# A change to a kernel

A Trainium2 kernel in Tile for eight cores. Each change is traced through the code before it is run; then its result is given, and at the end why.

## The inputs

From the reference program:

~~~python
kernel_name = 'mk_decoder_preln_d1_seqx_r8_3c7f6a'
~~~

The reference program's inputs, by name, type and shape, before any split over the cores:

~~~text
x: bfloat16 [64, 128, 128]
ctx_1024: bfloat16 [64, 77, 128]
L0_attn_Wq: bfloat16 [128, 128]
L0_attn_bq: bfloat16 [128]
L0_attn_Wk: bfloat16 [128, 128]
L0_attn_bk: bfloat16 [128]
L0_attn_Wv: bfloat16 [128, 128]
L0_attn_bv: bfloat16 [128]
L0_attn_Wo: bfloat16 [128, 128]
L0_attn_bo: bfloat16 [128]
L0_xattn_Wq: bfloat16 [16, 128, 8]
L0_xattn_bq: bfloat16 [16, 8]
L0_xattn_Wk: bfloat16 [16, 128, 8]
L0_xattn_bk: bfloat16 [16, 8]
L0_xattn_Wv: bfloat16 [16, 128, 8]
L0_xattn_bv: bfloat16 [16, 8]
L0_xattn_Wo: bfloat16 [128, 128]
L0_xattn_bo: bfloat16 [128]
L0_ffn_router_w: bfloat16 [128, 8]
L0_ffn_up_w: bfloat16 [7, 128, 512]
L0_ffn_gate_w: bfloat16 [7, 128, 512]
L0_ffn_down_w: bfloat16 [7, 512, 128]
L0_ffn_shared_up_w: bfloat16 [128, 512]
L0_ffn_shared_gate_w: bfloat16 [128, 512]
L0_ffn_shared_down_w: bfloat16 [512, 128]
~~~

## The kernel

This version passes the check below.

~~~python
import numpy as np
import ml_dtypes
import concourse.bass as bass
from concourse import mybir
from concourse.libnrt import get_dma_mask_from_physical, logical_to_physical_core_id, PhysicalAddress
BF = mybir.dt.bfloat16
F32 = mybir.dt.float32
ACT = mybir.ActivationFunctionType
OP = mybir.AluOpType
AX = mybir.AxisListType
PSUM = bass.MemoryType.PSUM
ALL = ("core_a", "core_b", "hbm")
NB, S, D, H, DH, T = 8, 128, 128, 16, 8, 77
NE, HID = 8, 512
SCALE = DH ** -0.5
def input_shard_spec():
    return {"x": (ALL, None, None), "ctx_1024": (ALL, None, None)}
def _consts():
    p = np.arange(128)
    d = p % 8
    ident = np.eye(128, dtype=np.float32)
    rot_t = np.zeros((128, 128), np.float32)
    for e in range(128):
        if e % 8 < 4:
            rot_t[e + 4, e] = -1.0
        else:
            rot_t[e - 4, e] = 1.0
    ones_m = np.zeros((128, 4, 32), np.float32)
    for j in range(4):
        ones_m[:, j, 8 * j:8 * j + 8] = 1.0
    ones_row = np.ones((128, 256), np.float32)
    cb = np.concatenate([ident, rot_t, ones_m.reshape(128, 128), ones_row], 1).astype(ml_dtypes.bfloat16)
    inv = 1.0 / 10000.0 ** ((d % 4).astype(np.float32) / 4.0)
    ang = inv[:, None].astype(np.float32) * np.arange(128, dtype=np.float32)[None, :]
    hm = np.stack([(p % 32) // 8 == j for j in range(4)], 1).astype(np.float32)
    cf = np.concatenate([np.cos(ang), np.sin(ang), hm], 1).astype(np.float32)
    return cb, cf
def kernel(tc, ins, outs):
    nc = tc.nc
    out = outs[0]
    cb_np, cf_np = _consts()
    cb_d = nc.inline_tensor(cb_np, name="cst_b")
    cf_d = nc.inline_tensor(cf_np, name="cst_f")
    from contextlib import ExitStack
    with ExitStack() as es:
        cp = es.enter_context(tc.tile_pool(name="const", bufs=1))
        wk = es.enter_context(tc.tile_pool(name="work", bufs=2))
        x_sb = cp.tile([128, NB, D], BF, name="x_sb")
        xr = ins["x"][:, :, :].rearrange("b s d -> s b d")
        cb = cp.tile([128, 640], BF, name="cb")
        cf = cp.tile([128, 260], F32, name="cf")
        wq = cp.tile([128, 4, 128], BF, name="wq")
        brow = cp.tile([1, 8, 128], BF, name="brow")
        ctx_sb = cp.tile([T, NB, D], BF, name="ctx_sb")
        xw = cp.tile([128, 4, 128], BF, name="xw")
        rw = cp.tile([128, NE], BF, name="rw")
        upw = cp.tile([128, NE, HID], BF, name="upw")
        gtw = cp.tile([128, NE, HID], BF, name="gtw")
        dnw = cp.tile([128, NE, 4, D], BF, name="dnw")
        def row(eng, i, ap):
            eng.dma_start(brow[:, i], ap.rearrange("(o d) -> o d", o=1))
        nc.sync.dma_start(x_sb[:, 0:2], xr[:, 0:2])
        nc.scalar.dma_start(cb[:], cb_d[:, :])
        nc.sync.dma_start(wq[:, 0], ins["L0_attn_Wq"][:, :])
        nc.scalar.dma_start(x_sb[:, 2:8], xr[:, 2:8])
        nc.sync.dma_start(wq[:, 1], ins["L0_attn_Wk"][:, :])
        nc.scalar.preload_act_table_set("natural_log_exp_and_others")
        nc.scalar.dma_start(ctx_sb[:], ins["ctx_1024"][:, :, :].rearrange("b s d -> s b d"))
        row(nc.sync, 0, ins["L0_attn_bq"][:])
        row(nc.sync, 1, ins["L0_attn_bk"][:])
        nc.sync.dma_start(cf[:], cf_d[:, :])
        row(nc.sync, 5, ins["L0_xattn_bk"][:, :].rearrange("h k -> (h k)"))
        nc.sync.dma_start(wq[:, 2], ins["L0_attn_Wv"][:, :])
        nc.sync.dma_start(wq[:, 3], ins["L0_attn_Wo"][:, :])
        row(nc.sync, 2, ins["L0_attn_bv"][:])
        row(nc.sync, 3, ins["L0_attn_bo"][:])
        for i, n in enumerate(["Wk", "Wv", "Wq"]):
            nc.gpsimd.dma_start(xw[:, (i + 1) % 3].rearrange("d (h k) -> d h k", h=H), ins["L0_xattn_" + n][:, :, :].rearrange("h d k -> d h k"))
        for i, n in ((4, "bq"), (6, "bv")):
            row(nc.sync, i, ins["L0_xattn_" + n][:, :].rearrange("h k -> (h k)"))
        row(nc.sync, 7, ins["L0_xattn_bo"][:])
        nc.sync.dma_start(xw[:, 3], ins["L0_xattn_Wo"][:, :])
        nc.sync.dma_start(rw[:], ins["L0_ffn_router_w"][:, :])
        nc.sync.dma_start(gtw[:, 7], ins["L0_ffn_shared_gate_w"][:, :])
        nc.sync.dma_start(upw[:, 7], ins["L0_ffn_shared_up_w"][:, :])
        nc.sync.dma_start(dnw[:, 7], ins["L0_ffn_shared_down_w"][:, :].rearrange("(c h) d -> h c d", h=128))
        nc.sync.dma_start(gtw[:, 0:7], ins["L0_ffn_gate_w"][:, :, :].rearrange("e d h -> d e h"))
        nc.sync.dma_start(upw[:, 0:7], ins["L0_ffn_up_w"][:, :, :].rearrange("e d h -> d e h"))
        for e in range(7):
            nc.sync.dma_start(dnw[:, e], ins["L0_ffn_down_w"][e, :, :].rearrange("(c h) d -> h c d", h=128))
        ident, rot2, ones_r = cb[:, 0:128], cb[:, 0:256], cb[:, 384:512]
        rot_t = cb[:, 128:256]
        csT, hm = cf[:, 0:256].rearrange("p (z s) -> p z s", z=2), cf[:, 256:260]
        ones256 = cb[:, 384:640]
        wT = cp.tile([128, 6, 128], BF, name="wT")
        bcol = cp.tile([128, 8], F32, name="bcol")
        bcb = cp.tile([128, 6], BF, name="bcb")
        crow = cp.tile([128, 2, 128], BF, name="crow")
        rrow = cp.tile([128, 4, 128], BF, name="rrow")
        nc.vector.memset(crow[:], 0.0)
        nc.vector.memset(rrow[:], 0.0)
        x1 = cp.tile([128, NB, D], F32, name="x1")
        x2 = cp.tile([128, NB, D], F32, name="x2")
        yT = cp.tile([128, 3, NB * S], BF, name="yT")
        vm = cp.tile([128, NB, H, 9], BF, name="vm")
        kT = cp.tile([128, NB * S], BF, name="kT")
        qbd = cp.tile([128, 2, 4, NB * S], BF, name="qbd")
        ctxT = cp.tile([128, NB * T], BF, name="ctxT")
        kxT = cp.tile([128, NB * T], BF, name="kxT")
        vx = cp.tile([T, NB, H, 9], BF, name="vx")
        warm = cp.tile([128, 128], BF, name="warm")
        nc.vector.memset(warm[:], 0.0)
        eps = cp.tile([128, 1], F32, name="eps")
        nc.vector.memset(eps[:], 1e-5)
        nc.vector.memset(vm[:, :, :, 8:9], 1.0)
        nc.vector.memset(vx[:, :, :, 8:9], 1.0)
        stage = cp.tile([128, 8, NB * D], BF, name="stage")
        with tc.tile_pool(name="pt", bufs=2, space=PSUM) as pt, tc.tile_pool(name="spool", bufs=2, space=PSUM) as spool, \
                tc.tile_pool(name="opool", bufs=1, space=PSUM) as opool, tc.tile_pool(name="fpool", bufs=1, space=PSUM) as fpool, tc.tile_pool(name="ppool", bufs=8) as ppool:
            one11 = cb[0:1, 384:385]
            def bias_cols(ps, lo, idx):
                for i, bi in enumerate(idx):
                    nc.tensor.matmul(ps[:, lo + i:lo + i + 1], brow[:, bi], one11, start=True, stop=True)
            def wprep_qk():
                wps = pt.tile([128, 512], F32, name="wps", tag="pt")
                nc.tensor.matmul(wps[:, 0:256], wq[:, 0], rot2, start=True, stop=True)
                nc.tensor.matmul(wps[:, 256:512], wq[:, 1], rot2, start=True, stop=True)
                bps = pt.tile([128, 512], F32, name="bps", tag="pt")
                bias_cols(bps, 0, [0, 1])
                fill(6)
                nc.vector.tensor_copy(bcb[:, 0:2], bps[:, 0:2])
                nc.vector.tensor_copy(wT[:, 0:4].rearrange("p a b -> p (a b)"), wps[:])
                for w in range(2):
                    nc.tensor.matmul(bps[0:1, 128 + 128 * w:256 + 128 * w], bcb[:, w:w + 1], rot_t, start=True, stop=True)
                nc.scalar.copy(rrow[0:1, 2:4].rearrange("p a b -> p (a b)"), brow[:, 0:2].rearrange("p a b -> p (a b)"))
                nc.scalar.copy(rrow[0:1, 0:2].rearrange("p a b -> p (a b)"), bps[0:1, 128:384])
            fpt = fpool.tile([128, 512], F32, name="fp")
            wtile = fpt[:, 384:512]
            def fill(n):
                for i in range(n):
                    nc.tensor.matmul(wtile, warm[:], warm[:], start=True, stop=True)
            def wprep_vo():
                wps = pt.tile([128, 512], F32, name="wps2", tag="pt")
                nc.tensor.matmul(wps[:, 0:128], wq[:, 2], ident, start=True, stop=True)
                nc.tensor.matmul(wps[:, 128:256], wq[:, 3], ident, start=True, stop=True)
                nc.scalar.copy(wT[:, 4:6].rearrange("p a b -> p (a b)"), wps[:, 0:256])
            def wprep_x():
                bps = pt.tile([128, 512], F32, name="bps2", tag="pt")
                bias_cols(bps, 0, [4, 2, 6])
                nc.vector.tensor_copy(bcol[:, 4:5], bps[:, 0:1])
                nc.vector.tensor_copy(bcb[:, 4:6], bps[:, 1:3])
                nc.tensor.matmul(bps[0:1, 128:256], bcb[:, 4:5], wT[:, 5], start=True, stop=True)
                nc.tensor.matmul(bps[0:1, 256:384], bcb[:, 5:6], xw[:, 3], start=True, stop=True)
                nc.vector.tensor_tensor(crow[0:1, 0], bps[0:1, 128:256], brow[:, 3], op=OP.add)
                nc.vector.tensor_tensor(crow[0:1, 1], bps[0:1, 256:384], brow[:, 7], op=OP.add)
            def ln_stats(src, ps, fin=True):
                n = 2 * len(ps)
                mv = wk.tile([128, 6, 2], F32, name="mv", bufs=6)
                st = wk.tile([128, 6, 6], F32, name="st", bufs=4)
                for i in range(n):
                    nc.vector.bn_stats(st[:, i], src[:, 2 * ps[0] + i])
                for i in range(n):
                    nc.vector.bn_aggr(mv[:, i], st[:, i])
                rstd = wk.tile([128, 6], F32, name="rstd", bufs=6)
                if fin:
                    ln_rstd(mv, rstd, n)
                return mv, rstd
            def ln_rstd(mv, rstd, n=2):
                lv = wk.tile([128, 6], F32, name="lv", bufs=4)
                nc.scalar.activation(lv[:, 0:n], mv[:, 0:n, 1], ACT.Ln, bias=eps[:])
                nc.scalar.activation(rstd[:, 0:n], lv[:, 0:n], ACT.Exp, scale=-0.5)
            def ln_y(src, p, mv, rstd, o, eng, y=None):
                if y is None:
                    y = wk.tile([128, 2, D], BF, name="y", bufs=4)
                if eng == "pool":
                    nm = wk.tile([128, 2], F32, name="nm", bufs=4)
                    nc.gpsimd.tensor_scalar(nm[:], mv[:, o:o + 2, 0], -1.0, 1.0, op0=OP.mult, op1=OP.mult)
                for i in range(2):
                    if eng == "pool":
                        nc.gpsimd.tensor_scalar(y[:, i], src[:, 2 * p + i], nm[:, i:i + 1], rstd[:, o + i:o + i + 1], op0=OP.add, op1=OP.mult)
                    else:
                        nc.vector.tensor_scalar(y[:, i], src[:, 2 * p + i], mv[:, o + i, 0:1], rstd[:, o + i:o + i + 1], op0=OP.subtract, op1=OP.mult)
                return y
            def ln_tp(y):
                tp = pt.tile([128, 512], BF, name="tp", tag="pt")
                for i in range(2):
                    nc.tensor.transpose(tp[:, i * 128:(i + 1) * 128], y[:, i], ident)
                return tp
            def ln_t(y, p, ph, eng):
                tp = ln_tp(y)
                (nc.scalar.copy if eng == "act" else nc.vector.tensor_copy)(yT[:, ph, p * 256:(p + 1) * 256], tp[:, 0:256])
            def masks(ph, p, qr, npool):
                for j in range(4):
                    qo = qbd[:, ph, j, p * 256:(p + 1) * 256]
                    if j < npool:
                        nc.gpsimd.tensor_scalar(qo, qr[:], hm[:, j:j + 1], 1.0, op0=OP.mult, op1=OP.mult)
                    else:
                        nc.vector.tensor_scalar(qo, qr[:], hm[:, j:j + 1], None, op0=OP.mult)
            def proj(p, w):
                ps = slice(p * 256, (p + 1) * 256)
                qp = pt.tile([128, 2, 256], F32, name="qp", tag="pt")
                for z in range(2):
                    nc.tensor.matmul(qp[:, z], rrow[:, w if z else 2 + w], ones256, start=True, stop=False)
                    nc.tensor.matmul(qp[:, z], wT[:, 2 * w + z], yT[:, 0, ps], start=False, stop=True)
                return qp
            def rope(p, w, qp):
                tt = wk.tile([128, 2, 256], BF, name="tt", bufs=4)
                nc.vector.tensor_tensor(tt[:].rearrange("p z (b s) -> p z b s", b=2), qp[:].rearrange("p z (b s) -> p z b s", b=2),
                                        csT.unsqueeze(2).to_broadcast([128, 2, 2, 128]), op=OP.mult)
                if w == 0:
                    qr = wk.tile([128, 256], BF, name="qr", bufs=3)
                    nc.vector.tensor_tensor(qr[:], tt[:, 0], tt[:, 1], op=OP.add)
                    masks(0, p, qr, 0)
                else:
                    nc.vector.tensor_tensor(kT[:, p * 256:(p + 1) * 256], tt[:, 0], tt[:, 1], op=OP.add)
            def prep_v(p):
                vp = pt.tile([128, 2, 128], F32, name="vp", tag="pt")
                for i in range(2):
                    nc.tensor.matmul(vp[:, i], yT[:, 0, (2 * p + i) * 128:(2 * p + i + 1) * 128], wT[:, 4], start=True, stop=True)
                nc.scalar.copy(vm[:, 2 * p:2 * p + 2, :, 0:8].rearrange("p b h d -> p (b h) d"), vp[:].rearrange("p b (h d) -> p (b h) d", h=H))
            def xproj(p):
                qp = pt.tile([128, 256], F32, name="xqp", tag="pt")
                nc.tensor.matmul(qp[:], xw[:, 0], yT[:, 1, p * 256:(p + 1) * 256], start=True, stop=True)
                qr = wk.tile([128, 256], BF, name="qr", bufs=3)
                nc.vector.tensor_scalar(qr[:], qp[:], bcol[:, 4:5], None, op0=OP.add)
                masks(1, p, qr, 0)
            def ctx_t():
                tp = spool.tile([128, 2, 4, 128], F32, name="sp")
                tb = tp[:].rearrange("p a h q -> p (a h q)").bitcast(BF).rearrange("p (a q) -> p a q", a=2)
                for b in range(NB):
                    nc.tensor.transpose(tb[:, b // 4, (b % 4) * 80:(b % 4) * 80 + T], ctx_sb[:, b], ident[0:T, 0:T])
                for g in range(2):
                    nc.scalar.copy(ctxT[:, g * 4 * T:(g + 1) * 4 * T].rearrange("p (b t) -> p b t", b=4),
                                   tb[:, g, 0:320].rearrange("p (b t) -> p b t", b=4)[:, :, 0:T])
            def ctx_k():
                n4 = 4 * T
                kp = spool.tile([128, 2, 4, 128], F32, name="sp")
                kf = kp[:].rearrange("p a h q -> p a (h q)")
                bias_cols(kf[:, 0], 400, [5])
                nc.scalar.copy(bcol[:, 5:6], kf[:, 0, 400:401])
                for g in range(2):
                    nc.tensor.matmul(kf[:, g, 0:n4], xw[:, 1], ctxT[:, g * n4:(g + 1) * n4], start=True, stop=True)
                nc.scalar.activation(kxT[:].rearrange("p (g n) -> p g n", g=2), kf[:, :, 0:n4], ACT.Identity, bias=bcol[:, 5:6])
            def ctx_v():
                vp = spool.tile([128, 2, 4, 128], F32, name="sp")
                for b in range(NB):
                    nc.tensor.matmul(vp[0:T, b // 4, b % 4], ctxT[:, b * T:(b + 1) * T], xw[:, 2], start=True, stop=True)
                nc.scalar.copy(vx[:, :, :, 0:8].rearrange("p b h d -> p (b h) d"), vp[0:T].rearrange("p g b (h d) -> p (g b h) d", h=H))
            cfg = [(kT, vm, 128, x_sb, x1), (kxT, vx, T, x1, x2)]
            pbs, sps, fps = {}, {}, {}
            def score(t, k):
                ph, p = divmod(t, 4)
                kt, nk = cfg[ph][0], cfg[ph][2]
                b = 2 * p + k // 2
                sp = sps[t, k] = spool.tile([128, 2, 4, 128], F32, name="sp")
                for gg in range(2):
                    g = 2 * (k % 2) + gg
                    nc.tensor.matmul(sp[0:nk, gg], kt[32 * g:32 * g + 32, b * nk:(b + 1) * nk],
                                     qbd[32 * g:32 * g + 32, ph, :, b * 128:(b + 1) * 128], start=True, stop=True)
            def expo(t, k):
                ph, p = divmod(t, 4)
                nk = cfg[ph][2]
                if k % 2 == 0:
                    pbs[t, k // 2] = ppool.tile([128, H, 128], BF, name="pb")
                sp = sps.pop((t, k))
                pq = pbs[t, k // 2][0:nk, 8 * (k % 2):8 * (k % 2) + 8]
                nc.scalar.activation(pq.rearrange("p h q -> p (h q)"), sp[0:nk].rearrange("p a h q -> p (a h q)"), ACT.Exp, scale=SCALE)
                if ph == 0:
                    nc.gpsimd.affine_select(pq, pq, pattern=[[0, 8], [1, 128]], compare_op=OP.is_ge, fill=0.0, base=0, channel_multiplier=-1)
            def av(t, bi):
                ph, p = divmod(t, 4)
                vt, nk = cfg[ph][1:3]
                if bi == 0:
                    fps[t, 0] = opool.tile([128, 2, H, 9], F32, name="ol")
                pb = pbs.pop((t, bi))
                for h in range(H):
                    nc.tensor.matmul(fps[t, 0][:, bi, h], pb[0:nk, h], vt[:, 2 * p + bi, h], start=True, stop=True)
            def norm(t):
                ol = fps.pop((t, 0))
                rl = wk.tile([128, 2, H], F32, name="rl", bufs=3)
                nc.vector.reciprocal(rl[:], ol[:, :, :, 8])
                on = fps[t, 1] = wk.tile([128, 2, H, 8], BF, name="on", bufs=3)
                nc.vector.tensor_tensor(on[:], ol[:, :, :, 0:8], rl[:].unsqueeze(3).to_broadcast([128, 2, H, 8]), op=OP.mult)
            def otr(t):
                on = fps.pop((t, 1))
                fp = fps[t, 2] = fpt
                tp = fp[:, 0:128].bitcast(BF)
                for bi in range(2):
                    nc.tensor.transpose(tp[:, bi * 128:(bi + 1) * 128], on[:, bi].rearrange("p h d -> p (h d)"), ident)
                oT = fps[t, 3] = wk.tile([128, 256], BF, name="oT", bufs=3)
                nc.vector.tensor_copy(oT[:], tp[:, 0:256])
            def wout(t):
                ph, p = divmod(t, 4)
                fp, oT = fps.pop((t, 2)), fps.pop((t, 3))
                wo = wT[:, 5] if ph == 0 else xw[:, 3]
                res, dst = cfg[ph][3:]
                yp = fp[:, 128:384].rearrange("p (b d) -> p b d", b=2)
                for bi in range(2):
                    nc.tensor.matmul(yp[:, bi], ones_r, crow[:, ph], start=True, stop=False)
                    nc.tensor.matmul(yp[:, bi], oT[:, bi * 128:(bi + 1) * 128], wo, start=False, stop=True)
                nc.vector.tensor_tensor(dst[:, 2 * p:2 * p + 2], yp, res[:, 2 * p:2 * p + 2], op=OP.add)
            E_ = mybir.EngineType
            with tc.manual_schedule(engines={E_.PE, E_.Activation, E_.DVE, E_.Pool}):
                fill(34)
                mv0, rs0 = ln_stats(x_sb, [0])
                wprep_qk()
                fill(12)
                y0 = ln_y(x_sb, 0, mv0, rs0, 0, "dve")
                ln_t(y0, 0, 0, "act")
                mv3, rs3 = ln_stats(x_sb, [1, 2, 3])
                fill(4)
                ys = {q: ln_y(x_sb, q, mv3, rs3, 2 * q - 2, "pool") for q in (1, 2, 3)}
                qp = proj(0, 0)
                kp = proj(0, 1)
                rope(0, 0, qp)
                rope(0, 1, kp)
                ctx_t()
                ln_t(ys.pop(1), 1, 0, "act")
                wprep_vo()
                ctx_k()
                prep_v(0)
                fill(4)
                ctx_v()
                prep_v(1)
                score(0, 0)
                wprep_x()
                lnx = {}
                FILL = [4, 3, 3, 2, 0, 0, 0, 0]
                for t in range(8):
                    p = t + 1
                    expo(t, 0)
                    score(t, 1)
                    if p < 4:
                        if p > 1:
                            prep_v(p)
                        qp = proj(p, 0)
                        rope(p, 0, qp)
                    if t > 0:
                        av(t - 1, 0)
                    if 2 <= t < 6:
                        lnx[t - 2] = ln_stats(x1, [t - 2], False)
                    fill(FILL[t])
                    expo(t, 1)
                    score(t, 2)
                    if 2 <= t < 6:
                        ln_rstd(*lnx[t - 2])
                    if p < 4:
                        kp = proj(p, 1)
                        rope(p, 1, kp)
                    if t > 0:
                        av(t - 1, 1)
                        norm(t - 1)
                    if 3 <= t < 7:
                        xproj(t - 3)
                    if 2 <= t < 6:
                        ys[t - 2] = ln_y(x1, t - 2, lnx[t - 2][0], lnx[t - 2][1], 0, "dve" if t == 2 else "pool")
                    fill(FILL[t])
                    expo(t, 2)
                    score(t, 3)
                    if t < 2:
                        tpl = ln_tp(ys.pop(t + 2))
                    fill(FILL[t])
                    if t > 2:
                        otr(t - 1)
                    expo(t, 3)
                    if t < 2:
                        nc.scalar.copy(yT[:, 0, (t + 2) * 256:(t + 3) * 256], tpl[:, 0:256])
                    if t < 7:
                        score(t + 1, 0)
                    if t in (1, 2):
                        otr(t - 1)
                    if t > 0:
                        wout(t - 1)
                    if 2 <= t < 6:
                        ln_t(ys.pop(t - 2), t - 2, 1, "dve")
                    if t >= 4:
                        nc.gpsimd.memset(stage[:, 2 * t - 8:2 * t - 6].rearrange("p r f -> p (r f)").bitcast(F32), 0.0)
                av(7, 0)
                av(7, 1)
                norm(7)
                otr(7)
                wout(7)
            def layernorm(src, p, ph, y):
                mv, rstd = ln_stats(src, [p])
                ln_y(src, p, mv, rstd, 0, "dve", y)
                ln_t(y, p, ph, "dve")
            yx = cp.tile([128, NE, NB * S], BF, name="yx")
            for g in range(2):
                y = wk.tile([128, 4, D], BF, name="y4")
                layernorm(x2, 2 * g, 2, y[:, 0:2])
                layernorm(x2, 2 * g + 1, 2, y[:, 2:4])
                gs = slice(g * 512, (g + 1) * 512)
                lp = pt.tile([128, 4, NE], F32, name="lp", tag="pt")
                for i in range(4):
                    b = g * 4 + i
                    nc.tensor.matmul(lp[:, i], yT[:, 2, b * 128:(b + 1) * 128], rw[:], start=True, stop=True)
                mx = wk.tile([128, 4], F32, name="mx")
                nc.vector.tensor_reduce(mx[:], lp[:], axis=AX.X, op=OP.max)
                lm = wk.tile([128, 4, NE], F32, name="lm")
                nc.vector.tensor_tensor(lm[:], lp[:], mx[:].unsqueeze(2).to_broadcast([128, 4, NE]), op=OP.subtract)
                ex = wk.tile([128, 4, NE], F32, name="ex")
                nc.scalar.activation(ex[:], lm[:], ACT.Exp)
                sm = wk.tile([128, 4], F32, name="sm")
                nc.vector.tensor_reduce(sm[:], ex[:], axis=AX.X, op=OP.add)
                pr = wk.tile([128, 4], F32, name="pr")
                nc.vector.reciprocal(pr[:], sm[:])
                oh = wk.tile([128, 4, NE], F32, name="oh")
                nc.vector.tensor_single_scalar(oh[:], lm[:], 0.0, op=OP.is_ge)
                mk = wk.tile([128, 4, NE], F32, name="mk")
                nc.vector.tensor_tensor(mk[:], oh[:], pr[:].unsqueeze(2).to_broadcast([128, 4, NE]), op=OP.mult)
                for e in range(7):
                    ys = wk.tile([128, 4, D], BF, name="ys")
                    for i in range(4):
                        nc.gpsimd.tensor_scalar(ys[:, i], y[:, i], mk[:, i, e:e + 1], 2.0, op0=OP.mult, op1=OP.mult)
                    tp = pt.tile([128, 512], BF, name="tp", tag="pt")
                    for i in range(4):
                        nc.tensor.transpose(tp[:, i * 128:(i + 1) * 128], ys[:, i], ident)
                    nc.vector.tensor_copy(yx[:, e, gs], tp[:])
        fin = cp.tile([128, NB, D], BF, name="fin")
        with tc.tile_pool(name="pg", bufs=2, space=PSUM) as pg, tc.tile_pool(name="pa", bufs=1, space=PSUM) as pa, tc.tile_pool(name="hp", bufs=6) as hp:
            for g in range(2):
                gs = slice(g * 512, (g + 1) * 512)
                acc = pa.tile([128, 4, 128], F32, name=f"acc{g}")
                order = [7, 0, 1, 2, 3, 4, 5, 6]
                for n, e in enumerate(order):
                    hs = []
                    for c in range(4):
                        gp = pg.tile([128, 512], F32, name="gp")
                        up = pg.tile([128, 512], F32, name="up")
                        nc.tensor.matmul(gp[:], gtw[:, e, c * 128:(c + 1) * 128], yT[:, 2, gs], start=True, stop=True)
                        nc.tensor.matmul(up[:], upw[:, e, c * 128:(c + 1) * 128], (yT[:, 2] if e == 7 else yx[:, e])[:, gs], start=True, stop=True)
                        sg = hp.tile([128, 512], BF, name="sg")
                        nc.scalar.activation(sg[:], gp[:], ACT.Silu)
                        hd = hp.tile([128, 512], BF, name="hd")
                        nc.vector.tensor_tensor(hd[:], up[:], sg[:], op=OP.mult)
                        hs.append(hd)
                    for i in range(4):
                        for c in range(4):
                            nc.tensor.matmul(acc[:, i], hs[c][:, i * 128:(i + 1) * 128], dnw[:, e, c], start=(n == 0 and c == 0 and i == 0), stop=(n == 7 and c == 3), skip_group_check=True)
                nc.vector.tensor_tensor(fin[:, g * 4:(g + 1) * 4], acc[:], x2[:, g * 4:(g + 1) * 4], op=OP.add)
        with tc.collective(replica_groups=[list(range(8))], shared_outs=[stage[:]], sems=1) as cc:
            (recv,) = cc.sems
            for arm in tc.SwitchCoreId([mybir.EngineType.Pool], n=128):
                rank = arm.logical % 8
                base = arm.logical - rank
                tgt = logical_to_physical_core_id(base, arm.node_id_4)
                if rank == 0:
                    tot = 0
                    for r in range(1, 8):
                        src = logical_to_physical_core_id(base + r, arm.node_id_4)
                        tot += bin(get_dma_mask_from_physical(src, tgt)).count("1")
                    cc.wait_entry_barrier(synchronizes=[stage[:]])
                    cc.wait_inc(recv, tot, acquire=[stage[:]])
                else:
                    ta = PhysicalAddress.from_phys(tgt)
                    cc.remote_dma(stage[:, rank], fin[:].rearrange("p b d -> p (b d)"), remote_sem=recv, pid=ta.pnc, routing_id=ta.rid,
                                  dma_engine_mask=get_dma_mask_from_physical(int(arm) % 128, tgt))
        ov = out[:, :, :].rearrange("(r b) s d -> s r b d", r=8)
        nc.sync.dma_start(ov[:, 0], fin[:])
        nc.sync.dma_start(ov[:, 1:8], stage[:, 1:8].rearrange("p r (b d) -> p r b d", b=NB))
~~~

## The check

Each version is built for the chip and then run in the instruction-level simulator with its race detector on. The run must end, and the outputs must be finite and agree with the reference within bounds. A version can fail by a data race, a semaphore race, a deadlock, NaN or inf, wrong values, a read of memory that it has not written, or a refusal by the build. The simulator fills memory that was never written with NaN and refuses most reads of bytes that still belong to an earlier tile. Tile gives a tile its slot at its first write; tiles of one tag take their slots in the order in which the code first writes them, while other ready work may be reordered; a deadlock over slots is found when the kernel is built. The race detector takes semaphore waits and drains, with what follows from them, as order. Queue order serves between TensorE's matmuls and transposes, except in the row-tile case below; on another engine it does not order a compute instruction's write after an earlier compute instruction's read, whatever the distance. It also counts as data races, when nothing orders them, two engines on one PSUM bank and 32-partition quadrant, reads included; two matmuls from different row tiles of one tiling mode into one bank and quadrant; and two Pool instructions in which different Q7 cores both read or both write the same 16 partitions, the cores being counted from each operand's start partition. A wait on an engine's compute instruction covers its earlier compute instructions. Most reads of SBUF or PSUM bytes last written under another tensor's name are refused, padding included.

## Change 1, to the kernel above

~~~diff
--- before.py
+++ after.py
@@ -5,6 +5,7 @@
 from concourse.libnrt import get_dma_mask_from_physical, logical_to_physical_core_id, PhysicalAddress
 BF = mybir.dt.bfloat16
 F32 = mybir.dt.float32
+I32 = mybir.dt.int32
 ACT = mybir.ActivationFunctionType
 OP = mybir.AluOpType
 AX = mybir.AxisListType
@@ -12,6 +13,8 @@
 ALL = ("core_a", "core_b", "hbm")
 NB, S, D, H, DH, T = 8, 128, 128, 16, 8, 77
 NE, HID = 8, 512
+RW = 132
+NOV = 7
 SCALE = DH ** -0.5
 def input_shard_spec():
     return {"x": (ALL, None, None), "ctx_1024": (ALL, None, None)}
@@ -25,22 +28,33 @@
             rot_t[e + 4, e] = -1.0
         else:
             rot_t[e - 4, e] = 1.0
-    ones_m = np.zeros((128, 4, 32), np.float32)
-    for j in range(4):
-        ones_m[:, j, 8 * j:8 * j + 8] = 1.0
     ones_row = np.ones((128, 256), np.float32)
-    cb = np.concatenate([ident, rot_t, ones_m.reshape(128, 128), ones_row], 1).astype(ml_dtypes.bfloat16)
+    tri = np.triu(np.ones((128, 128), np.float32), 1)
+    cb = np.concatenate([ident, rot_t, tri, ones_row], 1).astype(ml_dtypes.bfloat16)
     inv = 1.0 / 10000.0 ** ((d % 4).astype(np.float32) / 4.0)
     ang = inv[:, None].astype(np.float32) * np.arange(128, dtype=np.float32)[None, :]
     hm = np.stack([(p % 32) // 8 == j for j in range(4)], 1).astype(np.float32)
     cf = np.concatenate([np.cos(ang), np.sin(ang), hm], 1).astype(np.float32)
-    return cb, cf
+    e8, s7 = np.arange(8.0), np.arange(7.0)
+    rows = [1024 * e8, 8 - e8,
+            np.tile(128 * (s7 + 1), (7, 1)).ravel(),
+            (np.arange(7)[None, :] <= np.arange(6)[:, None]).ravel() * 1.0,
+            np.repeat(s7, 6),
+            128 * (1 + s7)]
+    row = np.concatenate(rows)
+    cr = np.concatenate([np.tile(row, (128, 1)), p[:, None] + 128.0 * e8[None, :]], 1).astype(np.float32)
+    ci = np.tile(np.arange(1024, dtype=np.float16), (128, 1))
+    return cb, cf, cr, ci
 def kernel(tc, ins, outs):
     nc = tc.nc
     out = outs[0]
-    cb_np, cf_np = _consts()
+    cb_np, cf_np, cr_np, ci_np = _consts()
+    NR = cr_np.shape[1]
     cb_d = nc.inline_tensor(cb_np, name="cst_b")
     cf_d = nc.inline_tensor(cf_np, name="cst_f")
+    cr_d = nc.inline_tensor(cr_np, name="cst_r")
+    ci_d = nc.inline_tensor(ci_np, name="cst_i")
+    disp = nc.dram_tensor("disp", [NE * 1024, RW], BF)
     from contextlib import ExitStack
     with ExitStack() as es:
         cp = es.enter_context(tc.tile_pool(name="const", bufs=1))
@@ -81,6 +95,12 @@
         row(nc.sync, 7, ins["L0_xattn_bo"][:])
         nc.sync.dma_start(xw[:, 3], ins["L0_xattn_Wo"][:, :])
         nc.sync.dma_start(rw[:], ins["L0_ffn_router_w"][:, :])
+        cr = cp.tile([128, NR], F32, name="cr")
+        nc.sync.dma_start(cr[:], cr_d[:, :])
+        zz = cp.tile([128, 14 * RW], BF, name="zz")
+        nc.gpsimd.memset(zz[:], 0.0)
+        for i in range(4):
+            nc.sync.dma_start(disp[i * 1792:(i + 1) * 1792, :].rearrange("(p j) c -> p (j c)", p=128), zz[:])
         nc.sync.dma_start(gtw[:, 7], ins["L0_ffn_shared_gate_w"][:, :])
         nc.sync.dma_start(upw[:, 7], ins["L0_ffn_shared_up_w"][:, :])
         nc.sync.dma_start(dnw[:, 7], ins["L0_ffn_shared_down_w"][:, :].rearrange("(c h) d -> h c d", h=128))
@@ -88,8 +108,12 @@
         nc.sync.dma_start(upw[:, 0:7], ins["L0_ffn_up_w"][:, :, :].rearrange("e d h -> d e h"))
         for e in range(7):
             nc.sync.dma_start(dnw[:, e], ins["L0_ffn_down_w"][e, :, :].rearrange("(c h) d -> h c d", h=128))
+        ci = cp.tile([128, 1024], mybir.dt.float16, name="ci")
+        nc.sync.dma_start(ci[:], ci_d[:, :])
         ident, rot2, ones_r = cb[:, 0:128], cb[:, 0:256], cb[:, 384:512]
-        rot_t = cb[:, 128:256]
+        rot_t, tri = cb[:, 128:256], cb[:, 256:384]
+        offs = np.cumsum([0, 8, 8, 49, 42, 42, 7, 8])
+        c_reg, c_ramp, c_thr, c_le, c_s, c_row, c_tok = [cr[:, offs[i]:offs[i + 1]] for i in range(7)]
         csT, hm = cf[:, 0:256].rearrange("p (z s) -> p z s", z=2), cf[:, 256:260]
         ones256 = cb[:, 384:640]
         wT = cp.tile([128, 6, 128], BF, name="wT")
@@ -184,7 +208,7 @@
             def ln_tp(y):
                 tp = pt.tile([128, 512], BF, name="tp", tag="pt")
                 for i in range(2):
-                    nc.tensor.transpose(tp[:, i * 128:(i + 1) * 128], y[:, i], ident)
+                    nc.tensor.transpose(tp[:, i * 128:(i + 1) * 128], y[:, i, 0:D], ident)
                 return tp
             def ln_t(y, p, ph, eng):
                 tp = ln_tp(y)
@@ -299,6 +323,51 @@
                     nc.tensor.matmul(yp[:, bi], ones_r, crow[:, ph], start=True, stop=False)
                     nc.tensor.matmul(yp[:, bi], oT[:, bi * 128:(bi + 1) * 128], wo, start=False, stop=True)
                 nc.vector.tensor_tensor(dst[:, 2 * p:2 * p + 2], yp, res[:, 2 * p:2 * p + 2], op=OP.add)
+            oh = cp.tile([128, NB, NE], BF, name="oh")
+            yext = []
+            for p in range(4):
+                ye_ = cp.tile([128, 2, RW], BF, name=f"yext{p}")
+                nc.gpsimd.tensor_copy(ye_[:].bitcast(F32)[:, :, 65:66], c_tok[:, 2 * p:2 * p + 2].unsqueeze(2))
+                yext.append(ye_)
+            scat = []
+            def router(p):
+                lp = pt.tile([128, 2, 2, NE], F32, name="lp", tag="pt")
+                for i in range(2):
+                    b = 2 * p + i
+                    nc.tensor.matmul(lp[:, 0, i], yT[:, 2, b * 128:(b + 1) * 128], rw[:], start=True, stop=True)
+                mx = wk.tile([128, 2], F32, name="mx")
+                nc.vector.tensor_reduce(mx[:], lp[:, 0], axis=AX.X, op=OP.max)
+                lm = wk.tile([128, 2, NE], F32, name="lm")
+                nc.vector.tensor_tensor(lm[:], lp[:, 0], mx[:].unsqueeze(2).to_broadcast([128, 2, NE]), op=OP.subtract)
+                ex = wk.tile([128, 2, NE], F32, name="ex")
+                nc.scalar.activation(ex[:], lm[:], ACT.Exp)
+                rr = wk.tile([128, 2, NE], F32, name="rr")
+                nc.vector.scalar_tensor_tensor(rr[:], lm[:], 0.0, c_ramp.unsqueeze(1).to_broadcast([128, 2, NE]), op0=OP.is_ge, op1=OP.mult)
+                m2 = wk.tile([128, 2], F32, name="m2")
+                nc.vector.tensor_reduce(m2[:], rr[:], axis=AX.X, op=OP.max)
+                ohp = oh[:, 2 * p:2 * p + 2]
+                nc.vector.tensor_tensor(ohp, rr[:], m2[:].unsqueeze(2).to_broadcast([128, 2, NE]), op=OP.is_equal)
+                sm = wk.tile([128, 2], F32, name="sm")
+                nc.vector.tensor_reduce(sm[:], ex[:], axis=AX.X, op=OP.add)
+                pr = wk.tile([128, 2], F32, name="pr")
+                nc.vector.reciprocal(pr[:], sm[:])
+                nc.vector.tensor_single_scalar(yext[p][:].bitcast(F32)[:, :, 64], pr[:], 2.0, op=OP.mult)
+                nprev = 2 * p
+                pos = lp[:, 1]
+                nc.tensor.matmul(pos.rearrange("p i e -> p (i e)"), tri, ohp.rearrange("p i e -> p (i e)"), start=True, stop=False, skip_group_check=True)
+                for j in range(nprev):
+                    nc.tensor.matmul(pos, ones_r, oh[:, j:j + 1].to_broadcast([128, 2, NE]), start=False, stop=False, skip_group_check=True)
+                nc.tensor.matmul(pos[:, 1], ones_r, oh[:, nprev], start=False, stop=True, skip_group_check=True)
+                ps = wk.tile([128, 2, NE], F32, name="ps")
+                nc.vector.tensor_tensor(ps[:], pos, c_reg.unsqueeze(1).to_broadcast([128, 2, NE]), op=OP.add)
+                nc.vector.tensor_tensor(ps[:], ps[:], ohp, op=OP.mult)
+                sl = wk.tile([128, 2], I32, name="sl")
+                with nc.allow_low_precision("row indices below 8192 are exact"):
+                    nc.vector.tensor_reduce(sl[:], ps[:], axis=AX.X, op=OP.add)
+                for i in range(2):
+                    ins_ = nc.gpsimd.indirect_dma_start(out=disp[:, :], out_offset=bass.IndirectOffsetOnAxis(ap=sl[:, i:i + 1], axis=0),
+                                                        in_=yext[p][:, i], in_offset=None)
+                    scat.append(ins_)
             E_ = mybir.EngineType
             with tc.manual_schedule(engines={E_.PE, E_.Activation, E_.DVE, E_.Pool}):
                 fill(34)
@@ -337,12 +406,13 @@
                         rope(p, 0, qp)
                     if t > 0:
                         av(t - 1, 0)
-                    if 2 <= t < 6:
-                        lnx[t - 2] = ln_stats(x1, [t - 2], False)
+                    if t >= 2:
+                        src, q = (x1, t - 2) if t < 6 else (x2, t - 6)
+                        lnx[t - 2] = ln_stats(src, [q], False)
                     fill(FILL[t])
                     expo(t, 1)
                     score(t, 2)
-                    if 2 <= t < 6:
+                    if t >= 2:
                         ln_rstd(*lnx[t - 2])
                     if p < 4:
                         kp = proj(p, 1)
@@ -352,8 +422,11 @@
                         norm(t - 1)
                     if 3 <= t < 7:
                         xproj(t - 3)
-                    if 2 <= t < 6:
-                        ys[t - 2] = ln_y(x1, t - 2, lnx[t - 2][0], lnx[t - 2][1], 0, "dve" if t == 2 else "pool")
+                    if t >= 2:
+                        ys[t - 2] = ln_y(src, q, lnx[t - 2][0], lnx[t - 2][1], 0, "dve" if t == 2 else "pool",
+                                         yext[q][:, :, 0:D] if t >= 6 else None)
+                    if t == 7:
+                        router(0)
                     fill(FILL[t])
                     expo(t, 2)
                     score(t, 3)
@@ -371,73 +444,117 @@
                         otr(t - 1)
                     if t > 0:
                         wout(t - 1)
-                    if 2 <= t < 6:
-                        ln_t(ys.pop(t - 2), t - 2, 1, "dve")
+                    if t >= 2:
+                        ln_t(ys.pop(t - 2), q, 1 if t < 6 else 2, "dve")
                     if t >= 4:
                         nc.gpsimd.memset(stage[:, 2 * t - 8:2 * t - 6].rearrange("p r f -> p (r f)").bitcast(F32), 0.0)
+                mv, rs = ln_stats(x2, [2])
                 av(7, 0)
                 av(7, 1)
                 norm(7)
+                ln_y(x2, 2, mv, rs, 0, "pool", yext[2][:, :, 0:D])
+                router(1)
                 otr(7)
+                ln_t(yext[2], 2, 2, "dve")
                 wout(7)
-            def layernorm(src, p, ph, y):
-                mv, rstd = ln_stats(src, [p])
-                ln_y(src, p, mv, rstd, 0, "dve", y)
-                ln_t(y, p, ph, "dve")
-            yx = cp.tile([128, NE, NB * S], BF, name="yx")
-            for g in range(2):
-                y = wk.tile([128, 4, D], BF, name="y4")
-                layernorm(x2, 2 * g, 2, y[:, 0:2])
-                layernorm(x2, 2 * g + 1, 2, y[:, 2:4])
-                gs = slice(g * 512, (g + 1) * 512)
-                lp = pt.tile([128, 4, NE], F32, name="lp", tag="pt")
-                for i in range(4):
-                    b = g * 4 + i
-                    nc.tensor.matmul(lp[:, i], yT[:, 2, b * 128:(b + 1) * 128], rw[:], start=True, stop=True)
-                mx = wk.tile([128, 4], F32, name="mx")
-                nc.vector.tensor_reduce(mx[:], lp[:], axis=AX.X, op=OP.max)
-                lm = wk.tile([128, 4, NE], F32, name="lm")
-                nc.vector.tensor_tensor(lm[:], lp[:], mx[:].unsqueeze(2).to_broadcast([128, 4, NE]), op=OP.subtract)
-                ex = wk.tile([128, 4, NE], F32, name="ex")
-                nc.scalar.activation(ex[:], lm[:], ACT.Exp)
-                sm = wk.tile([128, 4], F32, name="sm")
-                nc.vector.tensor_reduce(sm[:], ex[:], axis=AX.X, op=OP.add)
-                pr = wk.tile([128, 4], F32, name="pr")
-                nc.vector.reciprocal(pr[:], sm[:])
-                oh = wk.tile([128, 4, NE], F32, name="oh")
-                nc.vector.tensor_single_scalar(oh[:], lm[:], 0.0, op=OP.is_ge)
-                mk = wk.tile([128, 4, NE], F32, name="mk")
-                nc.vector.tensor_tensor(mk[:], oh[:], pr[:].unsqueeze(2).to_broadcast([128, 4, NE]), op=OP.mult)
-                for e in range(7):
-                    ys = wk.tile([128, 4, D], BF, name="ys")
-                    for i in range(4):
-                        nc.gpsimd.tensor_scalar(ys[:, i], y[:, i], mk[:, i, e:e + 1], 2.0, op0=OP.mult, op1=OP.mult)
-                    tp = pt.tile([128, 512], BF, name="tp", tag="pt")
-                    for i in range(4):
-                        nc.tensor.transpose(tp[:, i * 128:(i + 1) * 128], ys[:, i], ident)
-                    nc.vector.tensor_copy(yx[:, e, gs], tp[:])
+                mv, rs = ln_stats(x2, [3])
+                router(2)
+                ln_y(x2, 3, mv, rs, 0, "dve", yext[3][:, :, 0:D])
+                ln_t(yext[3], 3, 2, "dve")
+                router(3)
+                nc.scalar.preload_act_table_set("silu_and_others")
+            tot = pt.tile([128, NE], F32, name="tot", tag="pt")
+            for i in range(NB):
+                nc.tensor.matmul(tot[:], ones_r, oh[:, i], start=(i == 0), stop=(i == NB - 1))
+            sc = wk.tile([1, 8, 64], F32, name="sc", bufs=1)
+            NT = sc[:, 1, 0:7]
+            nc.vector.tensor_tensor(sc[:, 0, 0:49].rearrange("o (e k) -> o e k", k=7), tot[0:1, 0:7].unsqueeze(2).to_broadcast([1, 7, 7]),
+                                    c_thr[0:1].rearrange("o (e k) -> o e k", k=7), op=OP.is_gt)
+            nc.vector.tensor_reduce(NT, sc[:, 0, 0:49].rearrange("o (e k) -> o e k", k=7), axis=AX.X, op=OP.add)
+            nc.vector.tensor_tensor(sc[:, 2, 0:42].rearrange("o (e f) -> o e f", f=7), NT.unsqueeze(1).to_broadcast([1, 6, 7]),
+                                    c_le[0:1].rearrange("o (e f) -> o e f", f=7), op=OP.mult)
+            nc.vector.tensor_reduce(sc[:, 3, 0:6], sc[:, 2, 0:42].rearrange("o (e f) -> o e f", f=7), axis=AX.X, op=OP.add)
+            ind = sc[:, 4, 0:42].rearrange("o (s e) -> o s e", e=6)
+            nc.vector.tensor_tensor(ind, sc[:, 3, 0:6].unsqueeze(1).to_broadcast([1, 7, 6]), c_s[0:1].rearrange("o (s e) -> o s e", e=6), op=OP.is_le)
+            nc.vector.tensor_reduce(sc[:, 5, 0:7], ind, axis=AX.X, op=OP.add)
+            nc.vector.tensor_tensor(sc[:, 6, 0:42].rearrange("o (s e) -> o s e", e=6), ind, NT[:, 0:6].unsqueeze(1).to_broadcast([1, 7, 6]), op=OP.mult)
+            nc.vector.tensor_reduce(sc[:, 7, 0:7], sc[:, 6, 0:42].rearrange("o (s e) -> o s e", e=6), axis=AX.X, op=OP.add)
+            dyn = wk.tile([1, 2, 8], I32, name="dyn", bufs=1)
+            nc.vector.tensor_single_scalar(dyn[:, 0, 0:7], sc[:, 5, 0:7], 512.0, op=OP.mult)
+            nc.vector.scalar_tensor_tensor(sc[:, 7, 8:15], sc[:, 7, 0:7], -128.0, c_row[0:1], op0=OP.mult, op1=OP.add)
+            nc.vector.scalar_tensor_tensor(dyn[:, 1, 0:7], sc[:, 5, 0:7], 1024.0, sc[:, 7, 8:15], op0=OP.mult, op1=OP.add)
         fin = cp.tile([128, NB, D], BF, name="fin")
-        with tc.tile_pool(name="pg", bufs=2, space=PSUM) as pg, tc.tile_pool(name="pa", bufs=1, space=PSUM) as pa, tc.tile_pool(name="hp", bufs=6) as hp:
+        ye = cp.tile([128, 14, RW], BF, name="ye")
+        yet = cp.tile([128, 14, 128], BF, name="yet")
+        nc.sync.dma_start(ye[:, 0:7], disp[0:7168, :].rearrange("(e r p) c -> r p e c", e=7, p=128)[0])
+        _, ex_off = nc.values_load_multi_w_load_instructions(dyn[0:1, 0, 0:7], engines=[mybir.EngineType.PE], min_val=0, max_val=6 * 512)
+        for k, (eng, et) in enumerate([(nc.sync, mybir.EngineType.SP), (nc.scalar, mybir.EngineType.Activation)]):
+            lo, hi = [(0, 7), (7, 7)][k]
+            if lo == hi:
+                continue
+            _, rb = nc.values_load_multi_w_load_instructions(dyn[0:1, 1, lo:hi], engines=[et], min_val=0, max_val=7040)
+            for s_ in range(lo, hi):
+                eng.dma_start(ye[:, 7 + s_], disp[bass.ds(rb[s_ - lo], 128), :])
+        with tc.tile_pool(name="pg", bufs=2, space=PSUM) as pg, tc.tile_pool(name="pa", bufs=1, space=PSUM) as pa, \
+                tc.tile_pool(name="pd", bufs=2, space=PSUM) as pd, tc.tile_pool(name="hp", bufs=6) as hp:
+            acc = [pa.tile([128, 4, 128], F32, name=f"acc{g}") for g in range(2)]
+            gw, uw, dw = [w[:].rearrange(r) for w, r in ((gtw, "p e h -> p (e h)"), (upw, "p e h -> p (e h)"), (dnw, "p e c d -> p (e c d)"))]
             for g in range(2):
                 gs = slice(g * 512, (g + 1) * 512)
-                acc = pa.tile([128, 4, 128], F32, name=f"acc{g}")
-                order = [7, 0, 1, 2, 3, 4, 5, 6]
-                for n, e in enumerate(order):
-                    hs = []
+                hs = []
+                for c in range(4):
+                    gp = pg.tile([128, 512], F32, name="gp")
+                    up = pg.tile([128, 512], F32, name="up")
+                    nc.tensor.matmul(gp[:], gtw[:, 7, c * 128:(c + 1) * 128], yT[:, 2, gs], start=True, stop=True)
+                    nc.tensor.matmul(up[:], upw[:, 7, c * 128:(c + 1) * 128], yT[:, 2, gs], start=True, stop=True)
+                    sg = hp.tile([128, 512], BF, name="sg")
+                    nc.scalar.activation(sg[:], gp[:], ACT.Silu)
+                    hd = hp.tile([128, 512], BF, name="hd")
+                    nc.vector.tensor_tensor(hd[:], up[:], sg[:], op=OP.mult)
+                    hs.append(hd)
+                for i in range(4):
                     for c in range(4):
-                        gp = pg.tile([128, 512], F32, name="gp")
-                        up = pg.tile([128, 512], F32, name="up")
-                        nc.tensor.matmul(gp[:], gtw[:, e, c * 128:(c + 1) * 128], yT[:, 2, gs], start=True, stop=True)
-                        nc.tensor.matmul(up[:], upw[:, e, c * 128:(c + 1) * 128], (yT[:, 2] if e == 7 else yx[:, e])[:, gs], start=True, stop=True)
-                        sg = hp.tile([128, 512], BF, name="sg")
-                        nc.scalar.activation(sg[:], gp[:], ACT.Silu)
-                        hd = hp.tile([128, 512], BF, name="hd")
-                        nc.vector.tensor_tensor(hd[:], up[:], sg[:], op=OP.mult)
-                        hs.append(hd)
-                    for i in range(4):
-                        for c in range(4):
-                            nc.tensor.matmul(acc[:, i], hs[c][:, i * 128:(i + 1) * 128], dnw[:, e, c], start=(n == 0 and c == 0 and i == 0), stop=(n == 7 and c == 3), skip_group_check=True)
-                nc.vector.tensor_tensor(fin[:, g * 4:(g + 1) * 4], acc[:], x2[:, g * 4:(g + 1) * 4], op=OP.add)
+                        nc.tensor.matmul(acc[g][:, i], hs[c][:, i * 128:(i + 1) * 128], dnw[:, 7, c], start=(c == 0 and i == 0), stop=False, skip_group_check=True)
+            def slots(lo, hi):
+                tp = pd.tile([128, 512], BF, name="tpe", tag="pd")
+                for s_ in range(lo, hi):
+                    nc.tensor.transpose(tp[:, (s_ - lo) * 128:(s_ - lo + 1) * 128], ye[:, s_, 0:128], ident)
+                nc.scalar.copy(yet[:, lo:hi].rearrange("p s q -> p (s q)"), tp[:, 0:(hi - lo) * 128])
+            def expert_tile(s_):
+                if s_ < 7:
+                    w = lambda m, c: m[:, s_ * 512 + c * 128:s_ * 512 + (c + 1) * 128]
+                else:
+                    w = lambda m, c: m[:, bass.ds(ex_off[s_ - 7] + c * 128, 128)]
+                yf = ye[:, s_].bitcast(F32)
+                pm = hp.tile([128, 1024], BF, name="pm", bufs=3)
+                nc.vector.tensor_scalar(pm[:], ci[:], yf[:, 65:66], None, op0=OP.is_equal)
+                gp = pg.tile([128, 512], F32, name="gp")
+                up = pg.tile([128, 512], F32, name="up")
+                for c in range(4):
+                    nc.tensor.matmul(gp[:, c * 128:(c + 1) * 128], w(gw, c), yet[:, s_], start=True, stop=True)
+                for c in range(4):
+                    nc.tensor.matmul(up[:, c * 128:(c + 1) * 128], w(uw, c), yet[:, s_], start=True, stop=True)
+                sg = hp.tile([128, 512], BF, name="sg")
+                nc.scalar.activation(sg[:], gp[:], ACT.Silu)
+                hd = hp.tile([128, 512], BF, name="hd")
+                nc.vector.tensor_tensor(hd[:], up[:], sg[:], op=OP.mult)
+                rp = pd.tile([128, 512], F32, name="rp", tag="pd")
+                for c in range(4):
+                    nc.tensor.matmul(rp[:, 0:128], hd[:, c * 128:(c + 1) * 128], w(dw, c), start=(c == 0), stop=(c == 3))
+                rs_ = hp.tile([128, 128], BF, name="rs")
+                nc.scalar.activation(rs_[:], rp[:, 0:128], ACT.Copy, scale=yf[:, 64:65])
+                for i in range(NB):
+                    nc.tensor.matmul(acc[i // 4][:, i % 4], pm[:, i * 128:(i + 1) * 128], rs_[:], start=False, stop=(s_ == 13), skip_group_check=True)
+            slots(0, 4)
+            slots(4, 7)
+            for s_ in range(7):
+                expert_tile(s_)
+            slots(7, 11)
+            slots(11, 14)
+            for s_ in range(7, 14):
+                expert_tile(s_)
+            for g in range(2):
+                nc.vector.tensor_tensor(fin[:, g * 4:(g + 1) * 4], acc[g][:], x2[:, g * 4:(g + 1) * 4], op=OP.add)
         with tc.collective(replica_groups=[list(range(8))], shared_outs=[stage[:]], sems=1) as cc:
             (recv,) = cc.sems
             for arm in tc.SwitchCoreId([mybir.EngineType.Pool], n=128):
~~~

### Trace

1. The hunks in order.
 - Constants: the unused `ones_m` becomes `tri`, in the same `cb[:, 256:384]`. New are `cr` (fp32), `ci` (fp16) and a DRAM tensor `disp` [8192, 132].
 - Loads: `cr`, `zz`, four zeroing DMAs into `disp`, then `ci`.
 - `ln_tp` slices `y[:, i, 0:D]`.
 - `router(p)`: PSUM tag `pt`, persistent `oh` and `yext0..3`, two indirect scatters per pair.
 - The scheduled loop now runs the third layer norm at t=6,7, with a tail for pairs 2 and 3.
 - The old router and `yx` are removed. A scalar section fills `sc` and `dyn`.
 - `ye` is loaded from `disp`, with registers on PE and SP.
 - The FFN becomes a shared expert plus 14 tiles, with PSUM pools `pg`, `pa` and `pd`.

2. Constant columns. The row holds 8+8+49+42+42+7 = 156 values, then 8 token columns, so NR=164. `offs` is 0,8,16,65,107,149,156,164, and its seven ranges match. `c_tok` is p+128b. fp16 holds 0..1023 exactly, so `ci` compares exactly.

3. Which bytes of `disp` are written before they are read? Each zero DMA covers 1792 = 128·14 rows, with `zz` [128, 14·132]. Four cover rows 0..7167. Rows 7168..8191 (choice 7) receive only scatters. The fixed load reads `disp[0:7168]` at rows 1024e+p. The dynamic load reaches at most 7040+127 = 7167. No unwritten row is read.

4. Rows sent. `yext` is 132 bf16, or 66 fp32. Columns 0:128 come from `ln_y`, fp32 column 65 from the Pool copy of `c_tok`, and column 64 from `tensor_single_scalar(... pr ..., 2.0)`. All 132 are covered before the scatter, and the writers touch disjoint bytes. Every writer and both scatters go through Tile's access history; no hand-written semaphore is involved.

5. Scatter index. `tri[p,q]=1` for p<q, so the first matmul counts earlier tokens of the block.
 - For p=0 there is no j loop; `pos[:, 1]` adds block 0.
 - For p=2, j=0..3 adds four blocks to both columns, then block 4 to the second.
 - For p=3, j=0..5, then block 6.
 
 `c_reg` adds 1024e and `ohp` selects one. Counts stay below 1024 and indices at most 8191, exact in fp32, with `allow_low_precision` around the int32 reduction. `ohp` is one-hot even on a tie, because the ramp 8-e has distinct values. Indices are therefore unique, which the Trainium skill requires of one scatter.

6. Does the `start=True` on `pos` damage the logits in the same bank? The Trainium skill says `first_mm` clears bits, not data, across the bank. The two logit matmuls are complete groups, and `pos` writes other columns. It also needs `ohp`, which derives from `lm`, so the DVE reads of `lp[:, 0]` have finished by then. `ps` reads after the last `pos` matmul. Engines on this bank alternate through data dependences.

7. Timing of the layer norm in the scheduled loop.
 - t=6: `q=0`; x2 pair 0 was stored by `wout(4)` at t=5. `ln_t` at the end writes `yT[:, 2, 0:256]`.
 - t=7: q=1, from `wout(5)` at t=6. `router(0)` reads yT pair 0 from t=6.
 - Tail: stats of pair 2 follow `wout(6)`; `router(1)` uses pair 1 from the end of t=7. `ln_t(yext[2], ...)` precedes `router(2)`; stats of pair 3 follow `wout(7)`, then `router(3)`.
 
 For t=2..5, q=t-2 and src=x1, as before. The comprehension's own q does not leak. Every read has an earlier writer in program order.

8. Can manual order close a cycle? In `router`, PE logits go to DVE mx and lm, then ACT `ex`, with DVE rr, m2, ohp before sm; PE `pos` follows ohp, then DVE ps, sl, and Pool scatters. ACT's earlier entries (`expo(7,1)`, `ln_rstd`) need only earlier PE and DVE work. `lp` is released at `ps`, inside the same call, so the two `pt` slots keep moving. `sl` has two buffers: `router(2)` waits for `router(0)`'s scatters, which wait on the SP zero DMAs. Those need only the early Pool memset. No backward edge appears.

9. Overflow slots. `NT[e]` counts thresholds 128..896 below n, i.e. ceil(n/128)-1 for n>0. With at most 1024 tokens the sum is at most 7, so seven slots suffice. Example n0=300, n1=200: NT=2,1, cumulative 2,3,3,3,3,3.
 - s=0: expert 0, row 128.
 - s=1: row 256.
 - s=2: expert 1, consumed 2, row 1024+384-256=1152, correct.
 - s=3: expert 6, row 6144+512-384=6272, zeros unless expert 6 overflows.
 - s=6 with no overflow: 6144+896=7040, the stated maximum.
 
 Weight offset is 512·6 = 3072 at most; plus 384+128 gives 3584 of 4096. In bounds.

10. Does a zero padding row harm token 0? Its id 0 makes `pm[:, 0]` equal 1. The row's activations are 0, silu(0)·0 = 0, and the scale is 0, so `rs_` is 0 and the product adds nothing.

11. Algebra. The old code scaled the up input by 2·probability. Up and down are linear in it, so scaling at `rs_` by `yf[:, 64:65]` agrees up to bf16 rounding. `pm` puts row q back on block i, token t. Choice 7 is never tiled, matching the old `range(7)`.

12. PSUM. First phase: `pt` 2, `spool` 4, `opool` 1, `fpool` 1, eight banks; `tot` uses `pt`. Second: `pg` 4, `pa` 2, `pd` 2, eight. Each `acc[g]` is one 2 KiB bank with one `start` at c=0,i=0. Later columns find clear bits and overwrite; the experts then add. `tpe` transposes and `rp` starts lie in other banks. `slots(4,7)` reads only the 384 columns written.

13. Operand legality. Pool touches no PSUM. Each DVE instruction has at most one PSUM tensor (for example `tot`, `pos`, `up`, `acc`). Pointer scalars are fp32. All SBUF operand pairs in the new code start at partition 0. DMAs do not cast: `disp`, `zz`, `yext` and `ye` are bf16. The table name `silu_and_others` and the register loaders are outside the printed code; nothing printed contradicts them.

14. Space: removing `yx` frees 16 KiB. `zz`, `cr`, `ci`, `oh`, `yext`, `ye` and `yet` take 15920 bytes, and `hp` grows by 7680 bytes after the 32 KiB `ppool` has closed. This closes.

15. Weighing. No step reached a failure. The riskiest access is the dynamic read `disp[bass.ds(rb[s_ - lo], 128), :]` after the scatters. Its bytes are closed by the four zero DMAs and the 7040 bound, and its order rests on Tile tracking `disp`, named as the whole `disp[:, :]` by each scatter. A residual doubt stays over builder handling of the register loads. The forecast is a pass.

Verdict before the run: it passes the check (chance of passing: 77 in 100).

### Result

The version produced NaN or inf.

~~~text
concourse.bass_interp.WorkerFailure: Worker process crashed during simulation: 1 (exit code 1), 2 (exit code 1), 3 (exit code 1), 4 (exit code 1), 5 (exit code 1), 6 (exit code 1), 7 (exit code 1), 8 (exit code 1)
Worker 1 raised bass_rust.NonfiniteError: yext0_196 has 1 nan elements, 0.005918560606060606%
(The other workers' errors are in this exception's `raised`, and on stderr.)
~~~

## Trying a fix

The message reports 1 NaN in `yext0_196`, 0.00592%, which is 1 in 16896 = 128·132: the bf16 view `yext[p][:, i]` that a scatter reads. Every column is written. Fp32 column 64 holds `2*pr`; its low half, read alone as bf16 column 128, has arbitrary mantissa bits, and a pattern such as 0x7F81 or 0xFFxx is a NaN. The scatter line with `disp` declared `BF` sets this off. The row must be moved in a type whose elements all stay finite. As fp32, each bf16 pair takes its exponent from its upper, finite half, and columns 64 and 65 are real values. The zeroing and both loads from `disp` must follow; the loads would meet the same bits. Rounding the scale would lose precision.

~~~diff
--- before.py
+++ after.py
@@ -55,5 +55,5 @@
     cr_d = nc.inline_tensor(cr_np, name="cst_r")
     ci_d = nc.inline_tensor(ci_np, name="cst_i")
-    disp = nc.dram_tensor("disp", [NE * 1024, RW], BF)
+    disp = nc.dram_tensor("disp", [NE * 1024, RW // 2], F32)
     from contextlib import ExitStack
     with ExitStack() as es:
@@ -101,5 +101,5 @@
         nc.gpsimd.memset(zz[:], 0.0)
         for i in range(4):
-            nc.sync.dma_start(disp[i * 1792:(i + 1) * 1792, :].rearrange("(p j) c -> p (j c)", p=128), zz[:])
+            nc.sync.dma_start(disp[i * 1792:(i + 1) * 1792, :].rearrange("(p j) c -> p (j c)", p=128), zz[:].bitcast(F32))
         nc.sync.dma_start(gtw[:, 7], ins["L0_ffn_shared_gate_w"][:, :])
         nc.sync.dma_start(upw[:, 7], ins["L0_ffn_shared_up_w"][:, :])
@@ -367,5 +367,5 @@
                 for i in range(2):
                     ins_ = nc.gpsimd.indirect_dma_start(out=disp[:, :], out_offset=bass.IndirectOffsetOnAxis(ap=sl[:, i:i + 1], axis=0),
-                                                        in_=yext[p][:, i], in_offset=None)
+                                                        in_=yext[p][:].bitcast(F32)[:, i], in_offset=None)
                     scat.append(ins_)
             E_ = mybir.EngineType
@@ -487,5 +487,5 @@
         ye = cp.tile([128, 14, RW], BF, name="ye")
         yet = cp.tile([128, 14, 128], BF, name="yet")
-        nc.sync.dma_start(ye[:, 0:7], disp[0:7168, :].rearrange("(e r p) c -> r p e c", e=7, p=128)[0])
+        nc.sync.dma_start(ye[:].bitcast(F32)[:, 0:7], disp[0:7168, :].rearrange("(e r p) c -> r p e c", e=7, p=128)[0])
         _, ex_off = nc.values_load_multi_w_load_instructions(dyn[0:1, 0, 0:7], engines=[mybir.EngineType.PE], min_val=0, max_val=6 * 512)
         for k, (eng, et) in enumerate([(nc.sync, mybir.EngineType.SP), (nc.scalar, mybir.EngineType.Activation)]):
@@ -495,5 +495,5 @@
             _, rb = nc.values_load_multi_w_load_instructions(dyn[0:1, 1, lo:hi], engines=[et], min_val=0, max_val=7040)
             for s_ in range(lo, hi):
-                eng.dma_start(ye[:, 7 + s_], disp[bass.ds(rb[s_ - lo], 128), :])
+                eng.dma_start(ye[:, 7 + s_].bitcast(F32), disp[bass.ds(rb[s_ - lo], 128), :])
         with tc.tile_pool(name="pg", bufs=2, space=PSUM) as pg, tc.tile_pool(name="pa", bufs=1, space=PSUM) as pa, \
                 tc.tile_pool(name="pd", bufs=2, space=PSUM) as pd, tc.tile_pool(name="hp", bufs=6) as hp:
~~~

A row stays 264 bytes, now 66 fp32 elements, and `zz` gives 924 = 14·66 per partition. Both sides of every transfer are fp32, so nothing is cast and row indices keep their meaning. The bf16 reads that remain take columns 0:128 only, which are finite. The new risk is small, a view the builder might refuse; the larger one is a fault in the expert tiles that the early stop hid. Chance of passing: 81 in 100.

The patched version passed the check.

The run confirms that the fp32 views pass; it was not on a chip, where the patched rows carry the same bytes. The patch therefore only quiets the check. It gives up no overlap, but the test at the scatter now judges each feature pair by its upper half, so a NaN in the lower feature alone would not be seen there. The load hunks were not tested alone. "0xFFxx" is too wide: 0xFF00 to 0xFF7F are finite and 0xFF80 is an infinity; the NaNs are 0xFF81 to 0xFFFF.

## Why change 1 failed

The deciding rule, that a DMA operand is tested under the dtype of its access pattern, is read from the message together with the repair: `yext` stays declared BF, and only the view under which it is read changed. Token ids leave finite low halves. Before the change the only fp32 words written into a bf16 tile were the zeros of `stage`, whose halves are finite. The Trainium skill makes a plain DMA a memcpy: on a chip the bytes would arrive intact.

The trace in hindsight. Step 4 is true as far as it goes but stopped short. "All 132 are covered before the scatter, and the writers touch disjoint bytes" checked who wrote the bytes, and never asked what they mean under the reader's dtype. Step 13 stood beside it with "`disp`, `zz`, `yext` and `ye` are bf16" and took equal dtypes as sufficient, though the check fails any NaN it reports, even in a copy that does not cast.

The printed code showed both sides: `tile([128, 2, RW], BF, name=f"yext{p}")` against the two `bitcast(F32)` writes, then the scatter without a bitcast. Of 65536 half-word patterns 254 are NaN in bf16, about one in 258, and a core scatters 1024 such halves: if the patterns are about equally likely, some 4 NaNs are to be expected. Step 15 ranked the dynamic read as riskiest, although the first scatter comes earlier.

To carry over. When a change packs fp32 words into a bf16 tile and moves the row by DMA, check the dtype under which each mover reads those words: an arbitrary low half can be a bf16 NaN to the simulator though the copy preserves the bytes.
